# Row sums of the last step: the split between ScalarE and GpSimd, the folding scheme, the partial-sum slots, and the queues that load the last parts

A Trainium2 kernel in raw Bass, reviewed for correctness before it was run.

## The reference

~~~python
import numpy as np
import jax
import jax.numpy as jnp
def _softmax(x, axis=-1):
    return jax.nn.softmax(x, axis=axis)
def _gelu(x):
    return jax.nn.gelu(x, approximate=True)
def _silu(x):
    return jax.nn.silu(x)
def _sigmoid(x):
    return jax.nn.sigmoid(x)
def _layernorm(x, axis=-1, eps=1e-05):
    m = jnp.mean(x, axis=axis, keepdims=True)
    v = jnp.var(x, axis=axis, keepdims=True)
    return (x - m) / jnp.sqrt(v + eps)
def _scatter_add(tgt, idx, src, axis=0):
    return tgt.at[idx].add(src)
def _segment_sum(src, seg, n):
    return jax.ops.segment_sum(src, seg, n)
kernel_name = 'mk_rec_standalone_d1_rec_r8_07ea0b'
def setup_inputs(seed: int=0):
    np.random.seed(seed)
    _w = jnp.asarray
    def _rec_inputs():
        import jax
        import jax.numpy as jnp
        _rk = jax.random.key(seed)
        r_inputs = jax.random.uniform(jax.random.fold_in(_rk, 1), (1024, 12500), jnp.float32, 0.0, 1)
        return r_inputs
    r_inputs = _rec_inputs()
    def _L0_rec_setup():
        import jax, jax.numpy as jnp
        import numpy as np
        BATCH = 256
        BUCKETS = 12500
        DIM = 64
        key = jax.random.key(seed)
        k1, k2 = jax.random.split(key)
        inputs = jax.random.uniform(k1, (BATCH, BUCKETS), dtype=jnp.float32)
        embeddings = jax.random.normal(k2, (BUCKETS, DIM), dtype=jnp.float32)
        return {'inputs': inputs, 'embeddings': embeddings}
    _L0_rec_all = _L0_rec_setup()
    _L0_rec_in = {k: v for k, v in _L0_rec_all.items() if k in ('embeddings',)}
    del _L0_rec_all
    return {'r_inputs': r_inputs, 'L0_rec_embeddings': _L0_rec_in['embeddings']}
def reference(r_inputs, L0_rec_embeddings):
    import jax
    import jax.numpy as jnp
    def _L0_rec_ref(inputs, embeddings):
        import jax, jax.numpy as jnp
        import numpy as np
        BATCH = 256
        BUCKETS = 12500
        DIM = 64
        out = jnp.matmul(inputs, embeddings)
        s = jnp.sum(inputs, axis=-1, keepdims=True)
        out = jnp.where(s > 0, out / s, jnp.zeros_like(out))
        return out
    y = _L0_rec_ref(r_inputs, L0_rec_embeddings)
    return y
_drawn_inputs = setup_inputs
def setup_inputs(seed=0):
    import zlib
    import numpy as np
    out = dict(_drawn_inputs(seed))
    spreads = {}
    factors = {}
    for name, (base, spread) in spreads.items():
        noise = np.random.default_rng([zlib.crc32(name.encode()), seed]).standard_normal(out[name].shape)
        drawn = base * np.exp(spread * noise) if base else spread * noise
        out[name] = jnp.asarray(drawn.astype(out[name].dtype))
    for name, factor in factors.items():
        out[name] = (out[name] * factor).astype(out[name].dtype)
    return out
~~~

## The kernel before

This version passed the check below.

~~~python
import concourse.bass as bass
from concourse import mybir
from contextlib import ExitStack
def rec_kernel(nc: bass.Bass, x: bass.AP, emb: bass.AP, out: bass.AP):
    fp32 = mybir.dt.float32
    bf16 = mybir.dt.bfloat16
    u32 = mybir.dt.uint32
    ALU = mybir.AluOpType
    ACT = mybir.ActivationFunctionType
    AX = mybir.AxisListType
    BATCH, BUCKETS = x.shape
    DIM = emb.shape[1]
    P = 128
    ROWS = 32
    QUARTERS = P // ROWS
    QCOLS = BUCKETS // QUARTERS
    PAIR = 2 * ROWS
    PAIRS = 7
    CHUNKS = 2 * PAIRS
    COLS = PAIRS * PAIR
    STEPS = -(-QCOLS // COLS)
    LAST = STEPS - 1
    LAST_COLS = QCOLS - LAST * COLS
    LAST_FULL = LAST_COLS // PAIR
    LAST_REST = LAST_COLS % PAIR
    TILES = 4
    GROUPS = BATCH // ROWS // TILES
    TROWS = GROUPS * ROWS
    ALONE = 4
    BLOCKS = BATCH // P
    LOOPED = 6
    PARTS = [(4, 7), (0, 2), (2, 4)]
    SLOTS = STEPS + 2
    assert LOOPED == LAST and LOOPED % 2 == 0 and QCOLS * QUARTERS == BUCKETS
    x_view = x.rearrange("(g r) (i k) -> i r g k", r=ROWS, i=QUARTERS)
    def emb_rows(i, start, pairs):
        a = i * QCOLS + start
        return emb[bass.ds(a, pairs * PAIR), :].rearrange("(q r t) d -> r q (t d)", r=ROWS, t=2)
    ctx = ExitStack()
    with ctx:
        def sb(name, shape, dt=fp32):
            return ctx.enter_context(nc.sbuf_tensor(name, shape, dt))
        def ps(name):
            return ctx.enter_context(nc.psum_tensor(name, [P, 512], fp32))
        def sem(name):
            return ctx.enter_context(nc.semaphore(name))
        x_all = sb("x_all", [P, TILES * GROUPS, COLS])
        xt = [x_all[:, GROUPS * k:GROUPS * (k + 1), :] for k in range(TILES)]
        tt = [sb(f"transposed{k}", [P, CHUNKS, TROWS]) for k in range(TILES)]
        et = [sb(f"emb{n}", [P, PAIRS, 2 * DIM]) for n in range(2)]
        e_last = sb("emb_last", [P, PAIRS, 2 * DIM])
        dump = sb("dump", [P, GROUPS, COLS], bf16)
        folded = sb("folded", [P, 2, GROUPS, PAIR])
        table_dump = sb("table_dump", [P, 1])
        partial = sb("partial_sums", [P, SLOTS, TILES * GROUPS])
        quarter_sums = sb("quarter_sums", [P, TILES * GROUPS])
        ident = sb("ident", [P, P])
        fold = sb("fold", [P, ROWS])
        zeros = sb("zeros", [P, TROWS], bf16)
        acc_sb = [sb(f"acc_sb{h}", [P, TROWS]) for h in range(2)]
        inverse = sb("inverse", [P, BLOCKS])
        positive = sb("positive", [P, BLOCKS], u32)
        scaled = sb("scaled", [P, BLOCKS, DIM])
        result = sb("result", [P, BLOCKS, DIM])
        acc = [ps(f"acc{h}") for h in range(2)]
        sum_ps = ps("sum_ps")
        flip = [ps(f"flip{h}")[:, :].rearrange("p (b d) -> p b d", d=DIM)[:, 0:BLOCKS // 2] for h in range(2)]
        x_landed = [[sem(f"x_landed{q}_{k}") for k in range(TILES)] for q in range(2)]
        part_landed = [[sem(f"part_landed{h}_{m}") for m in range(len(PARTS))] for h in range(2)]
        e_landed = [sem(f"e_landed{n}") for n in range(2)]
        e_last_landed = sem("e_last_landed")
        tile_transposed = sem("tile_transposed")
        part_transposed = sem("part_transposed")
        tile_summed = sem("tile_summed")
        half_multiplied = [sem(f"half_multiplied{h}") for h in range(2)]
        zeros_ready = sem("zeros_ready")
        pads_ready = sem("pads_ready")
        pad_cleared = sem("pad_cleared")
        ident_zeroed = sem("ident_zeroed")
        ident_ready = sem("ident_ready")
        fold_ready = sem("fold_ready")
        quarters_ready = sem("quarters_ready")
        sums_folded = sem("sums_folded")
        scale_ready = sem("scale_ready")
        part_summed = sem("part_summed")
        fold_step = sem("fold_step")
        acc_copied = sem("acc_copied")
        flipped = sem("flipped")
        slots_zeroed = sem("slots_zeroed")
        result_zeroed = sem("result_zeroed")
        scaled_ready = sem("scaled_ready")
        result_ready = sem("result_ready")
        stored = sem("stored")
        block = ctx.enter_context(nc.Block())
        LOWER, UPPER = (1, 0), (2, 3)
        def tile_landed(eng, k, done):
            eng.wait_ge(x_landed[0][k], done)
            eng.wait_ge(x_landed[1][k], done)
        def held(eng, value):
            return value if isinstance(value, int) else eng.snap(value)
        def load_x(eng, quarters, k, start, cols=COLS):
            for i in quarters:
                eng.dma_start(xt[k][ROWS * i:ROWS * (i + 1), :, 0:cols],
                              x_view[i, :, GROUPS * k:GROUPS * (k + 1), bass.ds(start, cols)]
                              ).then_inc(x_landed[quarters is UPPER][k], 16)
        def part_cols(m):
            q0, q1 = PARTS[m]
            return q0 * PAIR, min(q1 * PAIR, LAST_COLS)
        def load_part(eng, h, m):
            c0, c1 = part_cols(m)
            g = slice(2 * GROUPS * h, 2 * GROUPS * (h + 1))
            for i in (0, 2, 1, 3):
                eng.dma_start(x_all[ROWS * i:ROWS * (i + 1), g, c0:c1],
                              x_view[i, :, g, LAST * COLS + c0:LAST * COLS + c1]
                              ).then_inc(part_landed[h][m], 16)
        ACT_SUMS = [(0, (0,), 0, LAST),
                    (0, (0,), 1, LAST),
                    (0, (1, 2), 0, LAST + 1),
                    (1, (0,), 2, LAST),
                    (1, (1,), 2, LAST + 1),
                    (1, (2,), 2, LAST + 2)]
        ADDED = [[(m, q) for m in parts for q in range(*PARTS[m])] for parts in ((1, 2), (0, 1, 2))]
        def load_e(eng, n, start):
            for i in reversed(range(QUARTERS)):
                eng.dma_start(et[n][ROWS * i:ROWS * (i + 1), :, :],
                              emb_rows(i, start, PAIRS)).then_inc(e_landed[n], 16)
        def load_e_last(eng):
            eng.wait_ge(pads_ready, 1)
            for i in range(QUARTERS):
                p = ROWS * i
                start = LAST * COLS
                eng.dma_start(e_last[p:p + ROWS, 0:LAST_FULL, :],
                              emb_rows(i, start, LAST_FULL)).then_inc(e_last_landed, 16)
                row = i * QCOLS + start + LAST_FULL * PAIR
                both = LAST_REST // 2
                eng.dma_start(e_last[p:p + both, LAST_FULL, :],
                              emb[row:row + 2 * both, :].rearrange("(r t) d -> r (t d)", t=2)
                              ).then_inc(e_last_landed, 16)
                if LAST_REST % 2:
                    eng.dma_start(e_last[p + both:p + both + 1, LAST_FULL, 0:DIM],
                                  emb[row + 2 * both:row + 2 * both + 1, :]).then_inc(e_last_landed, 16)
        def slot_free(eng, done):
            eng.wait_ge(tile_transposed, done)
            eng.wait_ge(tile_summed, done)
        def load_last_step(eng, parts):
            for h in range(2):
                slot_free(eng, 4 * (LAST - 1) + 2 * h + 2)
                for m in parts:
                    load_part(eng, h, m)
        E_LAST = 16 * QUARTERS * (2 + LAST_REST % 2)
        def store(eng, h):
            b = slice(BLOCKS // 2 * h, BLOCKS // 2 * (h + 1))
            eng.wait_ge(result_ready, h + 1)
            eng.dma_start(out.rearrange("(b p) d -> p b d", p=P)[:, b, :], result[:, b, :]).then_inc(stored, 16)
        @block.sync
        def _(sp):
            load_x(sp, LOWER, 0, 0)
            load_e(sp, 0, 0)
            for k in range(1, TILES):
                load_x(sp, LOWER, k, 0)
            load_e_last(sp)
            def next_step(s, n):
                start = held(sp, (s + 1) * COLS)
                e_free = held(sp, s + 1)
                for k in range(TILES):
                    slot_free(sp, held(sp, 4 * s + k + 1))
                    load_x(sp, LOWER, k, start)
                    if k == 1:
                        sp.wait_ge(half_multiplied[1], e_free)
                        load_e(sp, 1 - n, start)
            with sp.Fori(0, LOOPED // 2 - 1, 1) as two:
                for n in range(2):
                    next_step(two * 2 + n, n)
            next_step(LAST - 2, 0)
            load_last_step(sp, (0, 1))
            store(sp, 0)
            sp.wait_ge(stored, 32)
        @block.scalar
        def _(act):
            def sum_columns(k, slot, c0, c1):
                for n in range(GROUPS):
                    last = nc.scalar.activation(dump[:, n, 0:c1 - c0], xt[k][:, n, c0:c1], ACT.Copy,
                                                accum_out=partial[:, bass.ds(slot, 1), GROUPS * k + n])
                last.then_inc(tile_summed, 1)
            act.wait_ge(zeros_ready, 1)
            nc.scalar.activation(table_dump[:], zeros[:, 0:1], ACT.Copy)
            with act.Fori(0, LOOPED, 1) as s:
                landed = held(act, 32 * (s + 1))
                for k in range(TILES):
                    done = held(act, 4 * s + k + 1)
                    tile_landed(act, k, landed)
                    sum_columns(k, s, 0, COLS)
                    act.wait_ge(tile_summed, done)
            act.wait_ge(slots_zeroed, 1)
            for n, (h, parts, k, slot) in enumerate(ACT_SUMS):
                for m in parts:
                    act.wait_ge(part_landed[h][m], 64)
                sum_columns(k, slot, part_cols(parts[0])[0], part_cols(parts[-1])[1])
                act.wait_ge(tile_summed, 4 * LAST + n + 1)
            for h in range(2):
                act.wait_ge(half_multiplied[h], STEPS + 1)
                nc.scalar.copy(acc_sb[h][:], acc[h][:, 0:TROWS]).then_inc(acc_copied, 1)
            store(act, 1)
        @block.gpsimd
        def _(pool):
            nc.gpsimd.memset(e_last[:, LAST_FULL, :], 0.0).then_inc(pads_ready, 1)
            for k in range(TILES):
                load_x(pool, UPPER, k, 0)
            nc.gpsimd.memset(zeros[:], 0.0).then_inc(zeros_ready, 1)
            nc.gpsimd.memset(partial[:, LAST:, :], 0.0).then_inc(slots_zeroed, 1)
            nc.gpsimd.memset(result[:], 0.0).then_inc(result_zeroed, 1)
            nc.gpsimd.memset(ident[:], 0.0).then_inc(ident_zeroed, 1)
            pool.wait_ge(ident_zeroed, 1)
            nc.gpsimd.affine_select(out=ident[:], in_=ident[:], compare_op=ALU.not_equal, fill=1.0, base=0,
                                    pattern=[[-1, P]], channel_multiplier=1).then_inc(ident_ready, 1)
            with pool.Fori(0, LOOPED - 1, 1) as s:
                start = held(pool, (s + 1) * COLS)
                for k in range(TILES):
                    slot_free(pool, held(pool, 4 * s + k + 1))
                    load_x(pool, UPPER, k, start)
            load_last_step(pool, (2,))
            step = 0
            for h in range(2):
                x_tile = xt[2 * h + 1]
                pool.wait_ge(part_landed[h][ADDED[h][0][0]], 64)
                for n, (m, q) in enumerate(ADDED[h][1:]):
                    if m != ADDED[h][n][0]:
                        pool.wait_ge(part_landed[h][m], 64)
                    if n:
                        pool.wait_ge(fold_step, step)
                        so_far = folded[:, h]
                    else:
                        first = ADDED[h][0][1] * PAIR
                        so_far = x_tile[:, :, first:first + PAIR]
                    width = min(PAIR, LAST_COLS - q * PAIR)
                    nc.gpsimd.tensor_tensor(folded[:, h, :, 0:width], so_far[:, :, 0:width],
                                            x_tile[:, :, q * PAIR:q * PAIR + width],
                                            ALU.add).then_inc(fold_step, 1)
                    step += 1
        @block.vector
        def _(dve):
            def transpose_tile(k):
                nc.vector.transpose(
                    tt[k][:].rearrange("p j (n c) -> p n j c", c=ROWS),
                    xt[k].rearrange("p n (q r t) -> p (n q) t r", t=2, r=ROWS)).then_inc(tile_transposed, 1)
            dve.wait_ge(ident_ready, 1)
            nc.vector.tensor_reduce(fold[:], ident[:].rearrange("p (i r) -> p r i", r=ROWS),
                                    AX.X, ALU.add).then_inc(fold_ready, 1)
            with dve.Fori(0, LOOPED, 1) as s:
                landed = held(dve, 32 * (s + 1))
                free = held(dve, s + 1)
                for k in range(TILES):
                    tile_landed(dve, k, landed)
                    if k % 2 == 0:
                        dve.wait_ge(half_multiplied[k // 2], free)
                    transpose_tile(k)
            def transpose_part(h, m):
                q0, q1 = PARTS[m]
                if m == 0:
                    slot_free(dve, 4 * (LAST - 1) + 2 * h + 2)
                    for k in (2 * h, 2 * h + 1):
                        nc.vector.memset(xt[k][:, :, LAST_COLS:COLS], 0.0).then_inc(pad_cleared, 1)
                    dve.wait_ge(half_multiplied[h], STEPS)
                    dve.wait_ge(pad_cleared, 2 * h + 2)
                dve.wait_ge(part_landed[h][m], 64)
                for t in range(2):
                    for k in (2 * h, 2 * h + 1):
                        last = nc.vector.transpose(
                            tt[k][:, 2 * q0 + t:2 * q1:2, :].rearrange("p q (n c) -> p n q c", c=ROWS),
                            xt[k][:, :, q0 * PAIR:q1 * PAIR].rearrange("p n (q r t) -> p t n q r",
                                                                       t=2, r=ROWS)[:, t])
                    last.then_inc(part_transposed, 1)
            def sum_folded(h):
                k = 2 * h + 1
                dve.wait_ge(fold_step, sum(len(added) - 1 for added in ADDED[:h + 1]))
                nc.vector.tensor_reduce(partial[:, LAST + 1, GROUPS * k:GROUPS * (k + 1)],
                                        folded[:, h], AX.X, ALU.add).then_inc(part_summed, 1)
            def over_block(t, b):
                return t[:, b].unsqueeze(2).broadcast_to((P, BLOCKS // 2, DIM))
            for h in range(2):
                for m in range(len(PARTS)):
                    transpose_part(h, m)
                sum_folded(h)
            dve.wait_ge(tile_summed, 4 * LAST + len(ACT_SUMS))
            dve.wait_ge(part_summed, 2)
            nc.vector.tensor_reduce(quarter_sums[:], partial[:].rearrange("p s g -> p g s"),
                                    AX.X, ALU.add).then_inc(quarters_ready, 1)
            dve.wait_ge(sums_folded, 1)
            nc.vector.reciprocal(inverse[:], sum_ps[:, 0:BLOCKS]).then_inc(scale_ready, 1)
            nc.vector.tensor_scalar(positive[:], sum_ps[:, 0:BLOCKS], 0.0, None, ALU.is_gt).then_inc(scale_ready, 1)
            dve.wait_ge(scale_ready, 2)
            halves = [slice(0, BLOCKS // 2), slice(BLOCKS // 2, BLOCKS)]
            for h, b in enumerate(halves):
                dve.wait_ge(flipped, h + 1)
                nc.vector.tensor_tensor(scaled[:, b, :], flip[h], over_block(inverse, b),
                                        ALU.mult).then_inc(scaled_ready, 1)
            dve.wait_ge(result_zeroed, 1)
            for h, b in enumerate(halves):
                dve.wait_ge(scaled_ready, h + 1)
                nc.vector.copy_predicated(result[:, b, :], over_block(positive, b),
                                          scaled[:, b, :]).then_inc(result_ready, 1)
        @block.tensor
        def _(pe):
            def multiply(h, e, chunks=range(CHUNKS), tiles=(0, 1), final=False):
                for j in chunks:
                    for a in tiles:
                        mm = nc.tensor.matmul(acc[h][64 * a:64 * a + 64, 0:TROWS],
                                              e[:, j // 2, DIM * (j % 2):DIM * (j % 2 + 1)],
                                              tt[2 * h + a][:, j, :],
                                              start=False, stop=final and j == chunks[-1])
                return mm
            pe.wait_ge(zeros_ready, 1)
            for h in range(2):
                for a in range(2):
                    mm = nc.tensor.matmul(acc[h][64 * a:64 * a + 64, 0:TROWS], zeros[:, 0:DIM], zeros[:],
                                          start=True, stop=False)
                mm.then_inc(half_multiplied[h], 1)
            with pe.Fori(0, LOOPED // 2, 1) as two:
                for n in range(2):
                    pe.wait_ge(e_landed[n], 64 * two + 64)
                    for h in range(2):
                        pe.wait_ge(tile_transposed, 8 * two + (4 * n + 2 * h + 1))
                        multiply(h, et[n], range(ALONE), (0,))
                        pe.wait_ge(tile_transposed, 8 * two + (4 * n + 2 * h + 2))
                        multiply(h, et[n], range(ALONE, CHUNKS))
                        multiply(h, et[n], range(ALONE), (1,)).then_inc(half_multiplied[h], 1)
            def flip_half(h):
                pe.wait_ge(acc_copied, h + 1)
                for u in range(2):
                    mm = nc.tensor.transpose(flip[h][:, u::2, :],
                                             acc_sb[h][:, P * u:P * (u + 1)], ident[:])
                return mm
            pe.wait_ge(e_last_landed, E_LAST)
            pe.wait_ge(fold_ready, 1)
            for h in range(2):
                for m, (q0, q1) in enumerate(PARTS):
                    for t in range(2):
                        pe.wait_ge(part_transposed, 2 * (len(PARTS) * h + m) + t + 1)
                        last = multiply(h, e_last, range(2 * q0 + t, 2 * q1, 2),
                                        final=m == len(PARTS) - 1 and t == 1)
                last.then_inc(half_multiplied[h], 1)
            flip_half(0).then_inc(flipped, 1)
            pe.wait_ge(quarters_ready, 1)
            by_part = quarter_sums[:].rearrange("p (b w) -> p w b", w=4)
            for w in range(4):
                mm = nc.tensor.matmul(sum_ps[ROWS * w:ROWS * (w + 1), 0:BLOCKS], fold[:], by_part[:, w, :],
                                      start=True, stop=True)
            mm.then_inc(sums_folded, 1)
            flip_half(1).then_inc(flipped, 1)
_INS = ["r_inputs", "L0_rec_embeddings"]
_OUTS = [((1024, 64), "float32")]
def kernel(**inputs):
    import numpy as _np
    import concourse.bacc as _bacc
    from concourse import mybir as _mybir
    from concourse.bass_utils import run_bass_kernel_spmd as _run
    nc = _bacc.Bacc("TRN2", target_bir_lowering=False, num_devices=1)
    arrays, args = {}, []
    for name in _INS:
        a = _np.ascontiguousarray(inputs[name])
        arrays[f"in_{name}_dram"] = a
        args.append(nc.dram_tensor(f"in_{name}_dram", a.shape, _mybir.dt.from_np(a.dtype), kind="ExternalInput").ap())
    for i, (shape, dtype) in enumerate(_OUTS):
        dt = _mybir.dt.from_np(_np.dtype(dtype))
        args.append(nc.dram_tensor(f"out_{i}_dram", shape, dt, kind="ExternalOutput").ap())
    rec_kernel(nc, *args)
    r = _run(nc, [arrays], core_ids=[0])
    got = tuple(r.results[0][f"out_{i}_dram"] for i in range(len(_OUTS)))
    return got[0]
~~~

## The change

The last step's row sums are shared out more simply. ScalarE sums the wide first part of all four tiles and the other two parts of the even tiles. GpSimd folds the remaining 256 columns of each odd tile with two wide adds in place of a chain of narrow ones, and VectorE reduces what is left. With every slot of `partial` now written, one slot and its zeroing are dropped, and the sync queue takes over the last load of the second half so that GpSimd can begin folding sooner.

~~~diff
--- before.py
+++ after.py
@@ -29,9 +29,9 @@
     ALONE = 4
     BLOCKS = BATCH // P
     LOOPED = 6
     PARTS = [(4, 7), (0, 2), (2, 4)]
-    SLOTS = STEPS + 2
+    SLOTS = STEPS + 1
     assert LOOPED == LAST and LOOPED % 2 == 0 and QCOLS * QUARTERS == BUCKETS
     x_view = x.rearrange("(g r) (i k) -> i r g k", r=ROWS, i=QUARTERS)
     def emb_rows(i, start, pairs):
         a = i * QCOLS + start
@@ -49,9 +49,9 @@
         tt = [sb(f"transposed{k}", [P, CHUNKS, TROWS]) for k in range(TILES)]
         et = [sb(f"emb{n}", [P, PAIRS, 2 * DIM]) for n in range(2)]
         e_last = sb("emb_last", [P, PAIRS, 2 * DIM])
         dump = sb("dump", [P, GROUPS, COLS], bf16)
-        folded = sb("folded", [P, 2, GROUPS, PAIR])
+        folded = sb("folded", [P, 2, GROUPS, 2 * PAIR])
         table_dump = sb("table_dump", [P, 1])
         partial = sb("partial_sums", [P, SLOTS, TILES * GROUPS])
         quarter_sums = sb("quarter_sums", [P, TILES * GROUPS])
         ident = sb("ident", [P, P])
@@ -85,9 +85,8 @@
         part_summed = sem("part_summed")
         fold_step = sem("fold_step")
         acc_copied = sem("acc_copied")
         flipped = sem("flipped")
-        slots_zeroed = sem("slots_zeroed")
         result_zeroed = sem("result_zeroed")
         scaled_ready = sem("scaled_ready")
         result_ready = sem("result_ready")
         stored = sem("stored")
@@ -112,15 +111,10 @@
             for i in (0, 2, 1, 3):
                 eng.dma_start(x_all[ROWS * i:ROWS * (i + 1), g, c0:c1],
                               x_view[i, :, g, LAST * COLS + c0:LAST * COLS + c1]
                               ).then_inc(part_landed[h][m], 16)
-        ACT_SUMS = [(0, (0,), 0, LAST),
-                    (0, (0,), 1, LAST),
-                    (0, (1, 2), 0, LAST + 1),
-                    (1, (0,), 2, LAST),
-                    (1, (1,), 2, LAST + 1),
-                    (1, (2,), 2, LAST + 2)]
-        ADDED = [[(m, q) for m in parts for q in range(*PARTS[m])] for parts in ((1, 2), (0, 1, 2))]
+        OTHERS = (part_cols(1)[0], part_cols(2)[1])
+        WIDE = part_cols(1)[1]
         def load_e(eng, n, start):
             for i in reversed(range(QUARTERS)):
                 eng.dma_start(et[n][ROWS * i:ROWS * (i + 1), :, :],
                               emb_rows(i, start, PAIRS)).then_inc(e_landed[n], 16)
@@ -141,13 +135,12 @@
                                   emb[row + 2 * both:row + 2 * both + 1, :]).then_inc(e_last_landed, 16)
         def slot_free(eng, done):
             eng.wait_ge(tile_transposed, done)
             eng.wait_ge(tile_summed, done)
-        def load_last_step(eng, parts):
-            for h in range(2):
-                slot_free(eng, 4 * (LAST - 1) + 2 * h + 2)
-                for m in parts:
-                    load_part(eng, h, m)
+        def load_last_step(eng, h, parts):
+            slot_free(eng, 4 * (LAST - 1) + 2 * h + 2)
+            for m in parts:
+                load_part(eng, h, m)
         E_LAST = 16 * QUARTERS * (2 + LAST_REST % 2)
         def store(eng, h):
             b = slice(BLOCKS // 2 * h, BLOCKS // 2 * (h + 1))
             eng.wait_ge(result_ready, h + 1)
@@ -171,9 +164,10 @@
             with sp.Fori(0, LOOPED // 2 - 1, 1) as two:
                 for n in range(2):
                     next_step(two * 2 + n, n)
             next_step(LAST - 2, 0)
-            load_last_step(sp, (0, 1))
+            load_last_step(sp, 0, (0, 1))
+            load_last_step(sp, 1, (0, 1, 2))
             store(sp, 0)
             sp.wait_ge(stored, 32)
         @block.scalar
         def _(act):
@@ -190,14 +184,17 @@
                     done = held(act, 4 * s + k + 1)
                     tile_landed(act, k, landed)
                     sum_columns(k, s, 0, COLS)
                     act.wait_ge(tile_summed, done)
-            act.wait_ge(slots_zeroed, 1)
-            for n, (h, parts, k, slot) in enumerate(ACT_SUMS):
-                for m in parts:
-                    act.wait_ge(part_landed[h][m], 64)
-                sum_columns(k, slot, part_cols(parts[0])[0], part_cols(parts[-1])[1])
-                act.wait_ge(tile_summed, 4 * LAST + n + 1)
+            for h in range(2):
+                act.wait_ge(part_landed[h][0], 64)
+                for n, k in enumerate((2 * h, 2 * h + 1)):
+                    sum_columns(k, LAST, *part_cols(0))
+                    act.wait_ge(tile_summed, 4 * LAST + 3 * h + n + 1)
+                act.wait_ge(part_landed[h][1], 64)
+                act.wait_ge(part_landed[h][2], 64)
+                sum_columns(2 * h, LAST + 1, *OTHERS)
+                act.wait_ge(tile_summed, 4 * LAST + 3 * h + 3)
             for h in range(2):
                 act.wait_ge(half_multiplied[h], STEPS + 1)
                 nc.scalar.copy(acc_sb[h][:], acc[h][:, 0:TROWS]).then_inc(acc_copied, 1)
             store(act, 1)
@@ -206,9 +203,8 @@
             nc.gpsimd.memset(e_last[:, LAST_FULL, :], 0.0).then_inc(pads_ready, 1)
             for k in range(TILES):
                 load_x(pool, UPPER, k, 0)
             nc.gpsimd.memset(zeros[:], 0.0).then_inc(zeros_ready, 1)
-            nc.gpsimd.memset(partial[:, LAST:, :], 0.0).then_inc(slots_zeroed, 1)
             nc.gpsimd.memset(result[:], 0.0).then_inc(result_zeroed, 1)
             nc.gpsimd.memset(ident[:], 0.0).then_inc(ident_zeroed, 1)
             pool.wait_ge(ident_zeroed, 1)
             nc.gpsimd.affine_select(out=ident[:], in_=ident[:], compare_op=ALU.not_equal, fill=1.0, base=0,
@@ -217,27 +213,19 @@
                 start = held(pool, (s + 1) * COLS)
                 for k in range(TILES):
                     slot_free(pool, held(pool, 4 * s + k + 1))
                     load_x(pool, UPPER, k, start)
-            load_last_step(pool, (2,))
-            step = 0
-            for h in range(2):
-                x_tile = xt[2 * h + 1]
-                pool.wait_ge(part_landed[h][ADDED[h][0][0]], 64)
-                for n, (m, q) in enumerate(ADDED[h][1:]):
-                    if m != ADDED[h][n][0]:
-                        pool.wait_ge(part_landed[h][m], 64)
-                    if n:
-                        pool.wait_ge(fold_step, step)
-                        so_far = folded[:, h]
-                    else:
-                        first = ADDED[h][0][1] * PAIR
-                        so_far = x_tile[:, :, first:first + PAIR]
-                    width = min(PAIR, LAST_COLS - q * PAIR)
-                    nc.gpsimd.tensor_tensor(folded[:, h, :, 0:width], so_far[:, :, 0:width],
-                                            x_tile[:, :, q * PAIR:q * PAIR + width],
-                                            ALU.add).then_inc(fold_step, 1)
-                    step += 1
+            load_last_step(pool, 0, (2,))
+            for h in range(2):
+                k = 2 * h + 1
+                (a, _), (b, _) = part_cols(1), part_cols(2)
+                pool.wait_ge(part_landed[h][1], 64)
+                pool.wait_ge(part_landed[h][2], 64)
+                nc.gpsimd.tensor_tensor(folded[:, h], xt[k][:, :, a:a + WIDE], xt[k][:, :, b:b + WIDE],
+                                        ALU.add).then_inc(fold_step, 1)
+                pool.wait_ge(fold_step, 2 * h + 1)
+                nc.gpsimd.tensor_tensor(folded[:, h, :, 0:WIDE // 2], folded[:, h, :, 0:WIDE // 2],
+                                        folded[:, h, :, WIDE // 2:WIDE], ALU.add).then_inc(fold_step, 1)
         @block.vector
         def _(dve):
             def transpose_tile(k):
                 nc.vector.transpose(
@@ -271,18 +259,18 @@
                                                                        t=2, r=ROWS)[:, t])
                     last.then_inc(part_transposed, 1)
             def sum_folded(h):
                 k = 2 * h + 1
-                dve.wait_ge(fold_step, sum(len(added) - 1 for added in ADDED[:h + 1]))
+                dve.wait_ge(fold_step, 2 * h + 2)
                 nc.vector.tensor_reduce(partial[:, LAST + 1, GROUPS * k:GROUPS * (k + 1)],
-                                        folded[:, h], AX.X, ALU.add).then_inc(part_summed, 1)
+                                        folded[:, h, :, 0:WIDE // 2], AX.X, ALU.add).then_inc(part_summed, 1)
             def over_block(t, b):
                 return t[:, b].unsqueeze(2).broadcast_to((P, BLOCKS // 2, DIM))
             for h in range(2):
                 for m in range(len(PARTS)):
                     transpose_part(h, m)
                 sum_folded(h)
-            dve.wait_ge(tile_summed, 4 * LAST + len(ACT_SUMS))
+            dve.wait_ge(tile_summed, 4 * LAST + 6)
             dve.wait_ge(part_summed, 2)
             nc.vector.tensor_reduce(quarter_sums[:], partial[:].rearrange("p s g -> p g s"),
                                     AX.X, ALU.add).then_inc(quarters_ready, 1)
             dve.wait_ge(sums_folded, 1)
~~~

## The check

The check is the build for the chip, then a run in the instruction-level simulator with its race detector on. The run must end, and the outputs must be finite and agree with the reference within bounds. The ways it can end:

A. it passes
B. a data race: two accesses to the same memory (SBUF, PSUM or DRAM) that nothing orders, a PSUM bank conflict among them
C. a semaphore race: a wait that different increments can meet, or an increment or clear that is not ordered with a wait and can change what the wait sees
D. deadlock or hang: instructions wait on each other for ever, whether the build finds the cycle, the simulator stops, or the run times out
E. NaN or inf turns up in an output or on the way
F. wrong values: finite, but they differ from the reference by more than the check allows
G. a read of memory that was never written or still holds another tile's data, or an access out of bounds
H. the build refuses the kernel: no space, an operand or instruction that the hardware rules do not allow, or a check of the builder such as low-precision accumulation
I. the chip stops the program with an error

## The review, before the run

Numbers first. `QCOLS` is 3125, `COLS` 448, `STEPS` 7, `LAST` 6, `LAST_COLS` 437, `GROUPS` 8. `part_cols` gives 256..437, 0..128 and 128..256. So `OTHERS` is (0, 256) and `WIDE` is 128.

**Coverage of `partial`, now unzeroed.** This is the riskiest edit, because `SLOTS` falls to 8 and the memset is gone.
- Slots 0 to 5 are written by the ScalarE loop for every tile.
- Slot 6 gets `sum_columns(k, LAST, *part_cols(0))` for k = 0, 1, 2, 3.
- Slot 7 gets `sum_columns(2 * h, LAST + 1, *OTHERS)` for k = 0 and 2. `sum_folded` writes `GROUPS * k:GROUPS * (k + 1)` for k = 1 and 3.
- All 8 × 32 entries are written exactly once, and ScalarE and VectorE touch disjoint bytes of slot 7.
- `accum_out` must overwrite rather than add to memory. Slots 0 to 5 were never zeroed in the passing version, so it does.

**Columns summed.** Even tiles get 256..437 plus 0..256 on ScalarE. Odd tiles get 256..437 on ScalarE and 0..256 by folding. Nothing is missed or counted twice. The pad 437..448 is never summed.

**`tile_summed`.** The loop leaves 24. For h=0 the increments reach 25, 26, 27 and the waits are 25, 26, 27. For h=1 both run 28, 29, 30. VectorE waits for `4 * LAST + 6` = 30. The waits also order the reuse of `dump`.

**`fold_step`.** GpSimd adds two per half.
- `pool.wait_ge(fold_step, 2 * h + 1)` waits for 1, then 3. This orders the second add behind the first one's write. The Trainium skill's GPSIMD Engine Reference says consecutive Pool instructions are not a barrier between cores, and here the wait is present.
- VectorE waits for 2, then 4.
- The first add of h=1 may be issued without waiting for the last add of h=0. Both are on the same engine, and the earlier chain had the same shape (a wait for 3, with the fourth increment unguarded by the third). The two halves use separate regions of `folded`.

**Folding operands.** The first add writes all of `folded[:, h]`, [128, 8, 128], from columns 0..128 and 128..256. The second adds the upper 64 columns into the lower 64, with its output exactly on its first input, as the earlier in-place chain did. The reduce reads only `0:WIDE // 2`, so nothing unwritten or stale is read.

**Part loads.** Sync issues h=0 parts 0 and 1, then h=1 parts 0, 1 and 2. GpSimd issues h=0 part 2. Each `part_landed[h][m]` gets four DMAs of 16, which is the 64 that ScalarE, GpSimd and VectorE await.

**Overwriting x tiles.** Sync passes `slot_free` at 24 before h=1, so step 5 has been transposed and summed in tiles 2 and 3. Both of those readers had waited for the earlier loads to land, on either queue. GpSimd passes 22 before writing tiles 0 and 1. It no longer waits for 24, but it no longer writes tiles 2 and 3; it reads tile 3 only behind `part_landed[1][1]` and `part_landed[1][2]`. VectorE's pad memset covers columns no DMA or sum touches.

**Deadlock.** Sync's loads depend only on loop work. GpSimd then depends on those loads, and VectorE on GpSimd. There is no cycle. Dropping `slots_zeroed` removes both its wait and its increment.

**Space and build.** `folded` grows from 4 to 8 KiB per partition. The total is near 150 KiB of roughly 208. `part_cols` is defined before `OTHERS` and `WIDE`. PSUM, the matmuls, the flips and the stores are untouched.

**Numerics.** The sums stay fp32 over positive inputs; only their order changes.

The least trusted place is the shared `fold_step` counter across the two halves, but its values and single producer hold up.

Chances: A 93%, B 2%, C 2%, D 0.5%, E 0.5%, F 0.5%, G 0.5%, H 0.5%, I 0.5%.

Forecast: A

## The result

The version passed the check.

## Why

The version passed, and its predecessor passed the same check, so the new argument can keep to what the change touched and what depends on it.

**The unzeroed slots.** `partial` now has `STEPS + 1` = 8 slots of 32 columns and no memset, while the final VectorE reduce reads every byte of it. The loop fills slots 0 to 5. `sum_columns(k, LAST, *part_cols(0))` fills slot 6 for all four tiles. `sum_columns(2 * h, LAST + 1, *OTHERS)` and `sum_folded` fill slot 7, for the even and the odd tiles. Had `SLOTS` stayed at `STEPS + 2` with the memset gone, slot 8 would have been read unwritten, and the simulator fills such memory with NaN (not run). That `accum_out` needs no zeroed target follows from the earlier pass: its memset began at `LAST`, so slots 0 to 5 were not zeroed there either.

**The order before the final reduce.** ScalarE brings `tile_summed` from 24 to 30, one per sum, and VectorE waits for `4 * LAST + 6`. It also waits for both increments of `part_summed`. A wait one lower would have left the last ScalarE sum unordered with the reduce. One higher would never have been met (neither run).

**The in-place fold.** The second add reads what the first wrote, and `pool.wait_ge(fold_step, 2 * h + 1)` stands between them. The values are 1 and 3, and the first add of each half is the increment that reaches them. A wait for `h + 1` would have let the second half through at 2, before its first add had finished. A wait for `2 * h + 2` would have had GpSimd wait for an increment that comes later in its own queue (neither run).

The first add of the second half has no wait on the last add of the first half. Both use the same queue but separate regions of `folded`. The earlier chain did the same with its fourth increment, and passed.

**What the reduce reads.** After the second add the upper 64 columns of `folded` still hold first-level sums that are already in the lower 64. The reduce takes only `0:WIDE // 2`. Reducing the whole width would have counted 128 of each quarter's 3125 columns twice in the odd tiles. The outputs of those rows would have come out about 4 percent too small in magnitude (not run).

**The moved load.** Part 2 of the second half is now issued by sync, behind `slot_free` at 24. Each `part_landed[h][m]` still receives four DMAs of 16, and every reader waits for 64. GpSimd reads tile 3 only after `part_landed[1][1]` and `part_landed[1][2]`, so it no longer needs the wait for 24 itself.

**No cycle.** In code order GpSimd issues its one last-step load before its fold waits, and sync issues all its last-step loads before its store. Those loads depend only on loop work. VectorE's `sum_folded` then depends on GpSimd, which depends on no later VectorE instruction.

The evidence does not settle whether the change is faster, since no timing is shown. It also does not show how close the outputs are to the reference, only that they lie within bounds.

## On a chip

A simulator pass leaves the timing open: the Trainium skill's GPSIMD Engine Reference puts two-input elementwise adds at about half VectorE's speed, and nothing shown measures whether the wider adds finish sooner here. The same page warns that consecutive Pool instructions do not form a barrier between cores. By the code, the dependent pair of adds in each half has a semaphore wait between its two adds and keeps to its own partitions, so no fault is expected from that.

## The review in hindsight

The forecast of A was right. The deciding step was the count of `partial`: once its memset was gone, each of the 8 × 32 entries had to have exactly one writer. The review listed them, and took from the earlier version's unzeroed slots 0 to 5 that `accum_out` overwrites.

The values of `fold_step` and `tile_summed` were then worked out for both halves, which, with the counts of `part_landed` and the `slot_free` waits, closed the race, semaphore and hang cases.

One sentence is too broad. The review says that the pad memset "covers columns no DMA or sum touches". That is true of the last step only. In the looped steps, loads and sums cover all 448 columns, so columns 437 to 447 are touched there. What makes the memset safe against those earlier accesses is `slot_free(dve, 4 * (LAST - 1) + 2 * h + 2)` just before it. The change left that line alone, so the forecast did not suffer.

## What to carry to other kernels

When a change removes a memset, list every element that is read later and name the write that is ordered before that read; where a slot is left with no writer, shrinking the buffer or narrowing the read is part of the same edit. When a reduction folds in place, check that the last reader takes only the live part, because the rest still holds sums already counted. When a load moves to another queue, recount the increments on its semaphore, and check that the new queue carries the slot-free wait the old one had.
